# A change to a kernel

A Trainium2 kernel in raw Bass. Each change is traced through the code before it is run; then its result is given, and at the end why.

## The inputs

From the reference program:

~~~python
kernel_name = 'mk_adj_preln_d2_adj_r2_321b0d'
_drawn_inputs = setup_inputs
def setup_inputs(seed: int=0):
    np.random.seed(seed)
    _w = jnp.asarray
    def _rec_inputs():
        import jax
        import jax.numpy as jnp
        _gk = jax.random.key(seed)
        x = -0.0002928 + 1 * jax.random.normal(jax.random.fold_in(_gk, 1), (8, 1024, 128), jnp.float32)
        _a = jax.random.bernoulli(jax.random.fold_in(_gk, 2), 0.015625, (8, 1024, 1024))
        adj = _a.astype(jnp.int32)
        return (x, adj)
    x, adj = _rec_inputs()
    def _L0_gnn_setup():
        import jax, jax.numpy as jnp
        import numpy as np
        IN_F = 128
        OUT_F = 128
        ALPHA = 0.2
        def _xavier(key, shape, gain=1.414):
            fan_in, fan_out = (shape[0], shape[1])
            limit = gain * np.sqrt(6.0 / (fan_in + fan_out))
            return jax.random.uniform(key, shape, jnp.float32, -limit, limit)
        key = jax.random.key(seed)
        k1, k2, k3, k4 = jax.random.split(key, 4)
        B, N = (8, 1024)
        h = jax.random.normal(k1, (B, N, IN_F), jnp.float32)
        adj = jax.random.randint(k2, (B, N, N), 0, 2, jnp.int32)
        W = _xavier(k3, (IN_F, OUT_F))
        a = _xavier(k4, (2 * OUT_F, 1))
        return {'h': h, 'adj': adj, 'W': W, 'a': a}
    _L0_gnn_all = _L0_gnn_setup()
    _L0_gnn_in = {k: v for k, v in _L0_gnn_all.items() if k in ('W', 'a')}
    del _L0_gnn_all
    def _L1_gnn_setup():
        import jax, jax.numpy as jnp
        import numpy as np
        NEG_INF = -1000000000.0
        LEAKY_SLOPE = 0.2
        key = jax.random.key(seed)
        k1, k2, k3, k4 = jax.random.split(key, 4)
        B, N, D_in, D_out = (8, 1024, 128, 128)
        x = jax.random.normal(k1, (B, N, D_in), dtype=jnp.float32)
        adj_matrix = jax.random.randint(k2, (B, N, N), 0, 2, dtype=jnp.int32)
        W = jax.random.normal(k3, (D_out, D_in), dtype=jnp.float32) / np.sqrt(D_in)
        a = jax.random.normal(k4, (1, 2 * D_out), dtype=jnp.float32) / np.sqrt(2 * D_out)
        return {'x': x, 'adj_matrix': adj_matrix, 'W': W, 'a': a}
    _L1_gnn_all = _L1_gnn_setup()
    _L1_gnn_in = {k: v for k, v in _L1_gnn_all.items() if k in ('W', 'a')}
    del _L1_gnn_all
    return {'x': x, 'adj': adj, 'L0_gnn_W': _L0_gnn_in['W'], 'L0_gnn_a': _L0_gnn_in['a'], 'L1_gnn_W': _L1_gnn_in['W'], 'L1_gnn_a': _L1_gnn_in['a']}
def setup_inputs(seed=0):
    import zlib
    import numpy as np
    out = dict(_drawn_inputs(seed))
    spreads = {}
    factors = {}
    for name, (base, spread) in spreads.items():
        noise = np.random.default_rng([zlib.crc32(name.encode()), seed]).standard_normal(out[name].shape)
        drawn = base * np.exp(spread * noise) if base else spread * noise
        out[name] = jnp.asarray(drawn.astype(out[name].dtype))
    for name, factor in factors.items():
        out[name] = (out[name] * factor).astype(out[name].dtype)
    return out
~~~

## The kernel

This version passes the check below. Parts that the changes do not touch are left out, as marked.

~~~python
from contextlib import ExitStack
import concourse.bass as bass
from concourse import mybir
P = 128
F32 = mybir.dt.float32
I32 = mybir.dt.int32
ALU = mybir.AluOpType
ACT = mybir.ActivationFunctionType
AX_X = mybir.AxisListType.X
SLOPE = 0.2
EPS = 1e-5
EMPTY = 2.0 ** -112
Q_SCALE = 2.0 ** 80
def gat_two_layers(nc, x, adj, w0, w0t, a0, w1, w1t, a1, r_rows, out):
    B, T, _, N = adj.shape
    D = x.shape[2]
    C = D + 1
    E = D + 2
    BANK = 512
    NB = 3
    HALF = T // 2
    ADJ_SLOTS = 3
    LAST = 2 * B - 1
    LAST_SPLIT = T // 2
    WARM = (16, 4)
    EARLY_STATS = (1, 5, T)
    FIRST_PARTS = [(0, 1), (1, 2), (2, 4), (4, 6), (6, 8)]
    DRAIN = 2
    POOL_TILE = T
    bank_of = [(i // NB, i % NB) for i in range(T)]
    tiles_in = [NB, NB, T - 2 * NB]
    stages = [(l, b) for l in range(2) for b in range(B)]
    stage_of = {lb: n for n, lb in enumerate(stages)}
    SPREAD = (1,)
    last_parts = [(0, 3), (3, 5), (5, 6), (6, 7), (7, 8)]
    xv = x.rearrange("b (p t) d -> b p (t d)", t=T)
    ov = out.rearrange("b (p t) d -> b p (t d)", t=T)
    with ExitStack() as ctx:
        def sb(name, shape, dt=F32):
            return ctx.enter_context(nc.sbuf_tensor(name, shape, dt))
        def ps(name, shape):
            return ctx.enter_context(nc.psum_tensor(name, shape, F32))
        def sem(name):
            return ctx.enter_context(nc.semaphore(name))
# ... lines 45 to 58 left out
        shift = sb("shift", [P, T])
        between = sb("between", [P, T])
        vareps = sb("vareps", [P, T])
        rstd = sb("rstd", [P, T])
        rstd0 = sb("rstd0", [P, T])
        std0 = sb("std0", [P, T])
        q_rstd = sb("q_rstd", [P, T])
        xn = sb("xn", [P, T, D])
        hT = sb("hT", [P, T * P])
        hsums = sb("hsums", [P, 2, P])
        u_sums = sb("u_sums", [2, C])
        wh = sb("wh", [P, 2, T, C])
        ecol = sb("ecol", [P, T, 2])
        e_pair = sb("e_pair", [P, 2, T + 1])
        e_row = e_pair[:, 0, :]
        e2 = e_pair[:, 1, 0:T]
        emax = sb("emax", [P, 1])
        cmax = sb("cmax", [P, 1])
        zrow = sb("zrow", [P, T])
        from_max = sb("from_max", [P, T])
        sqr = sb("sqr", [P, 2, 3, T])
        row_r = sb("row_r", [P, 2, N])
        ROW = N + P
        in_row = sb("in_row", [P, ROW + 2 * C])
        row_parts = in_row[:, 0:ROW].rearrange("q (p t) -> q t p", t=T + 1)
        u_rows = in_row[:, ROW:ROW + 2 * C].rearrange("p (s c) -> p s c", s=2)
        uniform = sb("uniform", [P, 2, C])
        pbuf = sb("pbuf", [P, T, N])
        accs = sb("accs", [P, T, C])
        rec = sb("rec", [P, T])
        ex = sb("ex", [P, T, D])
        hp = accs[:, :, 0:D]
        acc = ps("acc", [P, NB, BANK])
        prj = ps("prj", [P, NB, BANK])
        tp = ps("tp", [P, 2 * BANK])
        HSUM0 = acc[:, NB - 1, 384:512]
        ROW0 = acc[:, 1, 0:P]
        WA = (prj[:, 0, 0:2], acc[:, 1, 0:2])
        UPAIR = tp[0:2, BANK:BANK + D]
        row_mem = nc.dram_tensor("row_mem", (ROW + 2 * C,), F32, kind="Internal").ap()
        TURNED = (tp[:, 0:2 * P], tp[:, BANK:BANK + 2 * P], acc[:, 1, 0:2 * P], acc[:, 2, 0:2 * P])
        USUM = prj[:, NB - 1, tiles_in[-1] * E:tiles_in[-1] * E + D]
        w_in = [sem(f"w_in{l}") for l in range(2)]
        x_half = sem("x_half")
        x_in = [sem(f"x_in{b}") for b in range(B)]
        adj_in = [[sem(f"adj_in{s}_{k}") for k in range(T // 2)] for s in range(ADJ_SLOTS)]
        out_stored = [sem(f"out_stored{b}") for b in range(B)]
        const_set = sem("const_set")
        sums_cleared = sem("sums_cleared")
        wa_done = [sem(f"wa_done{l}") for l in range(2)]
        wext_ready = [sem(f"wext_ready{l}") for l in range(2)]
        bn_half = sem("bn_half")
# ... lines 111 to 139 left out
        shift_ready = sem("shift_ready")
        xn_ready = sem("xn_ready")
        tr_done = sem("tr_done")
        hT_ready = sem("hT_ready")
        prj_done = sem("prj_done")
        e_copied = sem("e_copied")
        wh_ready = sem("wh_ready")
        emax_ready = sem("emax_ready")
        emax_spread = sem("emax_spread")
        cmax_ready = sem("cmax_ready")
        z_ready = sem("z_ready")
        args_ready = sem("args_ready")
        sqr_ready = sem("sqr_ready")
        q_ready = sem("q_ready")
        row_added = sem("row_added")
        row_sorted = sem("row_sorted")
        r_written = sem("r_written")
        row_in = sem("row_in")
        p_ready = sem("p_ready")
        p_used = sem("p_used")
        acc_done = sem("acc_done")
        acc_copied = sem("acc_copied")
        rec_ready = sem("rec_ready")
        hp_ready = sem("hp_ready")
        hp_free = sem("hp_free")
        ex_ready = sem("ex_ready")
        elu_ready = sem("elu_ready")
        x1_ready = sem("x1_ready")
        seeded_last = sem("seeded_last")
        last_ready = sem("last_ready")
        def x_at(b):
            s = b * T * D
            return x_sb[:, s:s + T * D]
        def x3_at(b):
            return x_at(b).rearrange("p (t d) -> p t d", t=T)
        def adj_at(n, t):
            s = ((n % ADJ_SLOTS) * T + t) * N
            return adj_sb[:, s:s + N]
        def pool_round(m):
            return m if m < 2 else m - 1
        def spread_rows(m):
            return len([k for k in SPREAD if k < m])
        def loaded_rows(m):
            return len([k for k in range(1, m + 1) if k not in SPREAD])
        def e_copies(m):
            return 3 * m + 3 if m < 2 else 2 * m + 4
        def written(m):
            return loaded_rows(m) + (m - 1) // 2
        def hsum_of(n):
            return hsums[:, (n // 2) % 2, n % 2:n % 2 + 1]
        def uniform_of(e):
            return uniform[:, e, :] if e < 2 else u_rows[:, e % 2, :]
        def xn_before(m):
            return T * m - HALF
        block = ctx.enter_context(nc.Block())
        @block.sync
        def _(sp):
            def load_x(b):
                sp.dma_start(x_at(b), xv[b]).then_inc(x_in[b], 16)
            def load_adj(n, k):
                if n >= ADJ_SLOTS:
                    sp.wait_ge(p_ready, T * (n - ADJ_SLOTS) + 2 * k + 2)
                s = ((n % ADJ_SLOTS) * T + 2 * k) * N
                sp.dma_start(adj_sb[:, s:s + 2 * N].rearrange("p (t n) -> p t n", t=2),
                             adj[stages[n][1], 2 * k:2 * k + 2].rearrange("t p n -> p t n")
                             ).then_inc(adj_in[n % ADJ_SLOTS][k], 16)
            def load_row(m):
                k = loaded_rows(m)
                sp.wait_ge(emax_ready, m + 1)
                if k > 1:
                    sp.wait_ge(row_in, 16 * (k - 1))
                sp.dma_start(row_mem[0:ROW].rearrange("(p t) -> p t", t=T + 1),
                             e_row).then_inc(r_written, 16)
                if m % 2 == 1:
                    sp.wait_ge(u_copied, m // 2)
                    sp.dma_start(row_mem[ROW:ROW + 2 * C].rearrange("(s c) -> s c", s=2),
                                 u_sums[:, :]).then_inc(r_written, 16)
                sp.wait_ge(r_written, 16 * written(m))
                if k > 1:
                    sp.wait_ge(row_sorted, k - 1)
                sp.wait_ge(acc_copied, NB * (m - 1))
                if m % 2 == 0:
                    sp.dma_start(in_row[:, 0:ROW], row_mem[0:ROW].partition_broadcast(P)
                                 ).then_inc(row_in, 16)
                else:
                    sp.dma_start(in_row[:, :], row_mem.partition_broadcast(P)).then_inc(row_in, 16)
            def store(b):
                sp.wait_ge(hp_free, stage_of[1, b] + 1)
                sp.dma_start(ov[b], x_at(b)).then_inc(out_stored[b], 16)
            sp.dma_start(x_sb[:, 0:HALF * D], xv[0][:, 0:HALF * D]).then_inc(x_half, 16)
            sp.dma_start(w_tr[:, 0, :], w0t).then_inc(wa_in, 16)
            sp.dma_start(a_cols[:, 0, :], a0).then_inc(wa_in, 16)
            sp.dma_start(w_ext[:, 0, 0:D], w0).then_inc(w_in[0], 16)
            load_x(1)
            for k in range(2):
# ... lines 235 to 254 left out
            for k, (lo, hi) in enumerate(last_parts):
                sp.wait_ge(last_ready, k + 1)
                sp.dma_start(ov[B - 1][:, lo * D:hi * D],
                             x_at(B - 1)[:, lo * D:hi * D]).then_inc(out_stored[B - 1], 16)
            for b in range(B):
                sp.wait_ge(out_stored[b], 16 * (len(last_parts) if b == B - 1 else 1))
        @block.gpsimd
        def _(pool):
            def centre(m):
                pool.wait_ge(bn_done, m + 1)
                nc.gpsimd.tensor_tensor(mean2[:, :], stats[:, :, 1], stats[:, :, 4],
                                        ALU.add).then_inc(pool_halves, 1)
                pool.wait_ge(pool_halves, 3 * pool_round(m))
                nc.gpsimd.tensor_scalar(negmean[:, :], mean2[:, :], -0.5, None,
                                        ALU.mult).then_inc(pool_means, 1)
            def variance(m):
                k = pool_round(m)
                pool.wait_ge(bn_done, m + 1)
                nc.gpsimd.tensor_tensor(mdiff[:, :], stats[:, :, 1], stats[:, :, 4],
                                        ALU.subtract).then_inc(pool_halves, 1)
                nc.gpsimd.tensor_tensor(m2sum[:, :], stats[:, :, 2], stats[:, :, 5],
                                        ALU.add).then_inc(pool_halves, 1)
                pool.wait_ge(pool_halves, 3 * k + 2)
                nc.gpsimd.tensor_tensor(between[:, :], mdiff[:, :], mdiff[:, :],
                                        ALU.mult).then_inc(pool_means, 1)
                nc.gpsimd.tensor_scalar(m2sum[:, :], m2sum[:, :], D * EPS, 4.0 / D, ALU.add,
                                        ALU.mult).then_inc(pool_means, 1)
                pool.wait_ge(pool_means, 3 * k + 2)
                nc.gpsimd.tensor_tensor(vareps[:, :], m2sum[:, :], between[:, :],
                                        ALU.add).then_inc(vareps_ready, 1)
            def normaliser(m):
                pool.wait_ge(vareps_ready, m + 1)
                if m > 1:
                    pool.wait_ge(xn_ready, xn_before(m))
                nc.gpsimd.tensor_tensor(rstd[:, :], vareps[:, :], neg_half[:, :],
                                        ALU.pow).then_inc(rstd_ready, 1)
                pool.wait_ge(rstd_ready, m)
                nc.gpsimd.tensor_tensor(shift[:, :], negmean[:, :], rstd[:, :],
                                        ALU.mult).then_inc(shift_ready, 1)
            def scale_wh_pool(m):
                pool.wait_ge(q_known, m + 1)
                nc.gpsimd.tensor_scalar(wh[:, m % 2, :, D], sqr[:, m % 2, 1, :], Q_SCALE, None,
                                        ALU.mult).then_inc(q_ready, 1)
                pool.wait_ge(q_ready, m + 1)
                for t in range(POOL_TILE, T):
                    k, s = bank_of[t]
                    nc.gpsimd.tensor_scalar(wh[:, m % 2, t, 0:D], prj[:, k, s * E:s * E + D],
                                            wh[:, m % 2, t, D:C], None,
                                            ALU.mult).then_inc(wh_ready, 1)
            nc.gpsimd.memset(ident[:, :], 0.0).then_inc(const_set, 1)
            pool.wait_ge(const_set, 1)
            nc.gpsimd.affine_select(out=ident[:, :], in_=ident[:, :],
                                    compare_op=ALU.not_equal, fill=1.0, base=0,
                                    pattern=[[-1, P]], channel_multiplier=1).then_inc(const_set, 1)
            nc.gpsimd.memset(neg_half[:, :], -0.5).then_inc(const_set, 1)
            nc.gpsimd.memset(uniform[:, :, D:C], EMPTY * N).then_inc(const_set, 1)
            nc.gpsimd.memset(u_sums[:, D:C], EMPTY * N).then_inc(const_set, 1)
            nc.gpsimd.memset(hsums[:, :, :], 0.0).then_inc(sums_cleared, 1)
            pool.wait_ge(const_set, 5)
            variance(0)
            pool.wait_ge(std0_ready, 1)
            pool.wait_ge(xn_ready, HALF)
            pool.wait_ge(xn_dve, HALF)
            for m in range(1, LAST + 1):
                if m != 2:
                    centre(m)
                    variance(m)
                normaliser(m)
                if m > 2:
                    scale_wh_pool(m - 1)
            scale_wh_pool(LAST)
        @block.scalar
        def _(act):
            def centre_first():
                act.wait_ge(mean0_ready, 1)
                src = x3_at(0)
                for t in range(HALF):
                    nc.scalar.activation(xn[:, t, :], src[:, t, :], ACT.Relu,
                                         bias=negmean[:, t:t + 1]).then_inc(xn_ready, 1)
            def copy_wa(l):
                act.wait_ge(wa_done[l], 1)
                nc.scalar.activation(w_ext[:, l, D:E], WA[l], ACT.Copy).then_inc(wext_ready[l], 1)
            def copy_hT_first(k):
                act.wait_ge(tr_pair, k + 1)
                nc.scalar.activation(hT[:, 2 * k * P:(2 * k + 2) * P], TURNED[k],
                                     ACT.Copy).then_inc(hT_pair if k < 2 else hT_ready, 1)
            def std_first():
                act.wait_ge(vareps_ready, 1)
                nc.scalar.activation(std0[:, :], vareps[:, :], ACT.Sqrt,
                                     scale=0.25).then_inc(std0_ready, 1)
            def load_table(func):
                nc.scalar.activation(act_gate[:, :], neg_half[:, 0:1], func, scale=-1.0)
            def copy_hsum_first():
                act.wait_ge(hsum_done, 1)
                act.wait_ge(sums_cleared, 1)
                nc.scalar.activation(hsum_of(0), HSUM0[:, 0:1], ACT.Copy).then_inc(hsum_ready, 1)
            def copy_row_first(h):
                if h == 0:
                    act.wait_ge(p_part, 3)
                else:
                    act.wait_ge(p_ready, 1)
                cols = slice(h * (N // 2), (h + 1) * (N // 2))
                nc.scalar.activation(row_r[:, 0, cols], tp[:, cols],
                                     ACT.Copy).then_inc(row0_ready, 1)
            def scale_wh_first(tiles):
                act.wait_ge(q_rstd_ready, 1)
                if tiles[-1] >= 2 * NB:
                    act.wait_ge(e_copied, 3)
                for t in tiles:
                    k, s = bank_of[t]
                    nc.scalar.activation(wh[:, 0, t, 0:D], prj[:, k, s * E:s * E + D], ACT.Copy,
                                         scale=q_rstd[:, t:t + 1]).then_inc(wh_ready, 1)
            def normalise(m, tiles=range(T)):
                if tiles[0] == 0:
                    act.wait_ge(tr_done, m)
                    act.wait_ge(shift_ready, m)
                    nc.scalar.activation(act_gate[:, :], shift[:, 0:1], ACT.Copy)
                src = x3_at(stages[m][1])
                for t in tiles:
                    nc.scalar.activation(xn[:, t, :], src[:, t, :], ACT.Identity,
                                         bias=shift[:, t:t + 1],
                                         scale=rstd[:, t:t + 1]).then_inc(xn_ready, 1)
            def copy_hT(m):
                act.wait_ge(tr_done, m + 1)
                if m // 2 == 2:
                    act.wait_ge(prj_done, 2)
                elif m // 2 > 2:
                    act.wait_ge(upair_done, m // 2 - 2)
                nc.scalar.activation(hT[:, :], tp[:, :], ACT.Relu, scale=2.0,
                                     accum_out=hsum_of(m)).then_inc(hT_ready, 1)
            def exps(m):
# ... lines 386 to 393 left out
                if m > 0:
                    act.wait_ge(q_known, m + 1)
                    nc.scalar.mul(wh[:, m % 2, :, D], sqr[:, m % 2, 1, :],
                                  Q_SCALE).then_inc(q_ready, 1)
            def exps_later(m):
                act.wait_ge(args_ready, m + 1)
                nc.scalar.activation(sqr[:, m % 2, 1, :], from_max[:, :], ACT.Exp,
                                     scale=SLOPE).then_inc(q_known, 1)
                nc.scalar.activation(sqr[:, m % 2, 0, :], from_max[:, :], ACT.Exp,
                                     scale=1.0 - SLOPE).then_inc(sqr_ready, 1)
            def scale_wh(m, tiles=range(T)):
                act.wait_ge(q_ready, m + 1)
                for t in tiles:
                    k, s = bank_of[t]
                    nc.scalar.activation(wh[:, m % 2, t, 0:D], prj[:, k, s * E:s * E + D],
                                         ACT.Copy,
                                         scale=wh[:, m % 2, t, D:C]).then_inc(wh_ready, 1)
            def copy_row(m):
                k = spread_rows(m)
                for h in range(2):
                    act.wait_ge(row_spread, 2 * k + h + 1)
                    cols = slice(h * (N // 2), (h + 1) * (N // 2))
                    nc.scalar.activation(row_r[:, m % 2, cols], tp[:, cols],
                                         ACT.Copy).then_inc(row_copied, 1)
            def make_row(m):
                k = loaded_rows(m)
                act.wait_ge(row_in, 16 * k)
                act.wait_ge(cmax_ready, m + 1)
                act.wait_ge(p_ready, T * (m - 1))
                nc.scalar.activation(row_r[:, m % 2, :].rearrange("q (t p) -> q t p", t=T),
                                     row_parts[:, 0:T, :], ACT.Relu,
                                     bias=cmax[:, 0:1]).then_inc(row_added, 1)
                act.wait_ge(row_added, k)
                nc.scalar.activation(row_r[:, m % 2, :], row_r[:, m % 2, :], ACT.Exp,
                                     scale=SLOPE - 1.0).then_inc(row_sorted, 1)
            def scale_accs(e):
                act.wait_ge(rec_ready, e + 1)
                for t in range(T):
                    op = nc.scalar.activation(hp[:, t, :], hp[:, t, :], ACT.Copy,
                                              scale=rec[:, t:t + 1])
                op.then_inc(hp_ready, 1)
            def elu_exp(e):
                l, b = stages[e]
                act.wait_ge(hp_ready, e + 1)
                if b > 0:
                    act.wait_ge(x1_ready, b)
                nc.scalar.activation(ex[:, :, :], hp, ACT.Exp).then_inc(ex_ready, 1)
                act.wait_ge(ex_ready, b + 1)
                nc.scalar.activation(ex[:, :, :], ex[:, :, :], ACT.Relu, bias=1.0,
                                     scale=-1.0).then_inc(elu_ready, 1)
            def seed_last():
                act.wait_ge(wh_ready, T * LAST + T)
                act.wait_ge(e_copied, e_copies(LAST))
                act.wait_ge(row_in, 16 * loaded_rows(LAST))
                for k in range(len(last_parts) - NB):
                    nc.scalar.activation(prj[:, k, 0:C], uniform_of(LAST), ACT.Copy).then_inc(seeded_last, 1)
            half = slice(HALF * D, T * D)
            nc.scalar.dma_start(x_sb[:, half], xv[0][:, half]).then_inc(x_in[0], 16)
# ... lines 452 to 473 left out
            scale_wh_first(range(T - 1, T))
            normalise(2, range(6))
            exps(1)
            normalise(2, range(6, T))
            copy_row(1)
            scale_wh(1)
            copy_hT(2)
            for n in range(1, LAST + 1):
                elu = stages[n - 1][0] == 0
                if n == LAST:
                    seed_last()
                scale_accs(n - 1)
                if n < LAST:
                    if elu:
                        elu_exp(n - 1)
                    if n + 2 <= LAST:
                        normalise(n + 2)
                    exps_later(n + 1)
                    make_row(n + 1)
                    scale_wh(n + 1, range(POOL_TILE))
                if n + 2 <= LAST:
                    copy_hT(n + 2)
        @block.vector
        def _(dve):
            def means_first(lo, hi, k):
                nc.vector.tensor_tensor(mean2[:, lo:hi], stats[:, lo:hi, 1], stats[:, lo:hi, 4],
                                        ALU.add).then_inc(mean0_sum, 1)
                dve.wait_ge(mean0_sum, k + 1)
                nc.vector.tensor_scalar(negmean[:, lo:hi], mean2[:, lo:hi], -0.5, None,
                                        ALU.mult).then_inc(mean0_ready, 1)
            def statistics_first():
                src = x3_at(0)
                dve.wait_ge(x_half, 16)
                nc.vector.memset(gate[:, :], 0.0)
                for t in range(HALF):
                    st = nc.vector.bn_stats(stats[:, t, :], src[:, t, :])
                st.then_inc(bn_half, 1)
# ... lines 511 to 520 left out
                for t in range(HALF, T):
                    nc.vector.tensor_scalar(xn[:, t, :], src[:, t, :], negmean[:, t:t + 1], 0.0,
                                            ALU.add, ALU.max).then_inc(xn_dve, 1)
            def statistics_second(tiles):
                src = x3_at(1)
                if tiles[0] == 0:
                    dve.wait_ge(x_in[1], 16)
                    dve.wait_ge(pool_halves, 2)
                    nc.vector.memset(gate[:, :], 0.0)
                for t in tiles:
                    st = nc.vector.bn_stats(stats[:, t, :], src[:, t, :])
                if tiles[-1] == T - 1:
                    st.then_inc(bn_done, 1)
            def statistics(m):
                l, b = stages[m]
                if l:
                    dve.wait_ge(x1_ready, b + 1)
                else:
                    dve.wait_ge(x_in[b], 16)
                dve.wait_ge(vareps_ready, m)
                nc.vector.memset(gate[:, :], 0.0)
                src = x3_at(b)
                for t in range(T):
                    st = nc.vector.bn_stats(stats[:, t, :], src[:, t, :])
                st.then_inc(bn_done, 1)
            def moments(m):
                dve.wait_ge(bn_done, m + 1)
                dve.wait_ge(shift_ready, m - 1)
                nc.vector.tensor_tensor(mdiff[:, :], stats[:, :, 1], stats[:, :, 4],
                                        ALU.subtract).then_inc(halves_done, 1)
                nc.vector.scalar_tensor_tensor(m2sum[:, :], stats[:, :, 2], D * EPS, stats[:, :, 5],
                                               ALU.add, ALU.add).then_inc(halves_done, 1)
                nc.vector.tensor_tensor(mean2[:, :], stats[:, :, 1], stats[:, :, 4],
                                        ALU.add).then_inc(halves_done, 1)
                dve.wait_ge(halves_done, 3)
                nc.vector.tensor_tensor(between[:, :], mdiff[:, :], mdiff[:, :],
                                        ALU.mult).then_inc(mean_ready, 1)
                nc.vector.tensor_scalar(negmean[:, :], mean2[:, :], -0.5, None,
                                        ALU.mult).then_inc(mean_ready, 1)
                dve.wait_ge(mean_ready, 2)
                nc.vector.scalar_tensor_tensor(vareps[:, :], m2sum[:, :], 4.0 / D, between[:, :],
                                               ALU.mult, ALU.add).then_inc(vareps_ready, 1)
            def copy_e_first():
                dve.wait_ge(prj_done, 1)
                dve.wait_ge(rstd0_ready, 1)
                for lo, hi, k0, k1 in ((0, 2 * NB, 0, 2), (2 * NB, T, 2, NB)):
# ... lines 567 to 569 left out
                    nc.vector.tensor_tensor(
                        ecol[:, lo:hi, :].rearrange("p (b s) e -> p b s e", b=k1 - k0), raw,
                        by.unsqueeze(3).to_broadcast([P, k1 - k0, w, 2]),
                        ALU.mult).then_inc(e_copied, 1)
                dve.wait_ge(e_copied, 2)
                nc.vector.tensor_reduce(emax[:, :], ecol[:, :, 1], AX_X, ALU.max).then_inc(emax_ready, 1)
            def uniform_first():
                dve.wait_ge(usum_done, 1)
                nc.vector.tensor_scalar(uniform[:, 0, 0:D], USUM, EMPTY, None,
                                        ALU.mult).then_inc(e_copied, 1)
            def copy_e(m):
                dve.wait_ge(prj_done, m + 1)
                full = prj[:, 0:2, 0:NB * E].rearrange("p b (s e) -> p b s e", e=E)[:, :, :, D:E]
                nc.vector.tensor_copy(ecol[:, 0:2 * NB, :].rearrange("p (b s) e -> p b s e", b=2),
                                      full).then_inc(e_copied, 1)
                part = prj[:, 2, 0:tiles_in[2] * E].rearrange("p (s e) -> p s e", e=E)[:, :, D:E]
                nc.vector.tensor_copy(ecol[:, 2 * NB:T, :], part).then_inc(e_copied, 1)
                nc.vector.tensor_scalar(uniform[:, m, 0:D], USUM, EMPTY, None,
                                        ALU.mult).then_inc(e_copied, 1)
                dve.wait_ge(e_copied, e_copies(m))
                nc.vector.tensor_reduce(emax[:, :], ecol[:, :, 1], AX_X, ALU.max).then_inc(emax_ready, 1)
            def copy_e_later(m):
                dve.wait_ge(prj_done, m + 1)
                full = prj[:, 0:2, 0:NB * E].rearrange("p b (s e) -> p b s e", e=E)[:, :, :, D:E]
                nc.vector.tensor_copy(e_pair[:, :, 0:2 * NB].rearrange("p e (b s) -> p b s e", b=2),
                                      full).then_inc(e_copied, 1)
                part = prj[:, 2, 0:tiles_in[2] * E].rearrange("p (s e) -> p s e", e=E)[:, :, D:E]
                nc.vector.tensor_copy(e_pair[:, :, 2 * NB:T].rearrange("p e t -> p t e"),
                                      part).then_inc(e_copied, 1)
                dve.wait_ge(e_copied, e_copies(m))
                nc.vector.tensor_reduce(e_row[:, T:T + 1], e2, AX_X,
                                        ALU.max).then_inc(emax_ready, 1)
            def copy_u(n):
                k = n // 2
                dve.wait_ge(upair_done, k)
                if k > 1:
                    dve.wait_ge(r_written, 16 * written(n - 1))
                nc.vector.tensor_scalar(u_sums[:, 0:D], UPAIR, EMPTY, None,
                                        ALU.mult).then_inc(u_copied, 1)
            def exp_args_first():
                dve.wait_ge(emax_spread, 1)
                nc.vector.tensor_reduce(cmax[:, :], tp[:, 0:P], AX_X, ALU.max).then_inc(cmax_ready, 1)
                dve.wait_ge(cmax_ready, 1)
                nc.vector.tensor_scalar(zrow[:, :], ecol[:, :, 0], cmax[:, 0:1], 0.0, ALU.add,
                                        ALU.max).then_inc(z_ready, 1)
                nc.vector.tensor_scalar(from_max[:, :], ecol[:, :, 1], cmax[:, 0:1], None,
                                        ALU.subtract).then_inc(args_ready, 1)
            def exp_args(m):
                dve.wait_ge(emax_spread, m + 1)
                nc.vector.tensor_reduce(cmax[:, :], tp[:, 0:P], AX_X, ALU.max).then_inc(cmax_ready, 1)
                dve.wait_ge(cmax_ready, m + 1)
                nc.vector.tensor_scalar(zrow[:, :], ecol[:, :, 0], cmax[:, 0:1], 0.0, ALU.add,
                                        ALU.max).then_inc(z_ready, 1)
                nc.vector.tensor_scalar(from_max[:, :], ecol[:, :, 1], cmax[:, 0:1], None,
                                        ALU.subtract).then_inc(args_ready, 1)
            def exp_args_later(m):
                dve.wait_ge(row_in, 16 * loaded_rows(m))
                nc.vector.tensor_reduce(cmax[:, :], row_parts[:, T, :], AX_X,
                                        ALU.max).then_inc(cmax_ready, 1)
                dve.wait_ge(cmax_ready, m + 1)
                nc.vector.tensor_scalar(from_max[:, :], e2, cmax[:, 0:1], None,
                                        ALU.subtract).then_inc(args_ready, 1)
            def masks_first():
                dve.wait_ge(adj_in[0][0], 16)
                dve.wait_ge(sqr_ready, 1)
                for q, (lo, hi) in enumerate(FIRST_PARTS):
                    cols = slice(lo * P, hi * P)
                    if lo in (0, 1, HALF):
                        dve.wait_ge(r_spread, (0, 1, HALF).index(lo) + 1)
                    nc.vector.scalar_tensor_tensor(
                        pbuf[:, 0, cols], ROW0 if lo == 0 else tp[:, cols], sqr[:, 0, 0, 0:1], adj_at(0, 0)[:, cols],
                        ALU.max, ALU.min).then_inc(p_part if hi < T else p_ready, 1)
                for h in range(2):
                    cols = slice(h * (N // 2), (h + 1) * (N // 2))
                    dve.wait_ge(row0_ready, h + 1)
                    nc.vector.scalar_tensor_tensor(
                        pbuf[:, 1, cols], row_r[:, 0, cols], sqr[:, 0, 0, 1:2],
                        adj_at(0, 1)[:, cols],
                        ALU.max, ALU.min).then_inc(p_part if h == 0 else p_ready, 1)
            def masks(n, tiles):
                for t in tiles:
                    dve.wait_ge(adj_in[n % ADJ_SLOTS][t // 2], 16 * (n // ADJ_SLOTS + 1))
                    if n == 0:
                        dve.wait_ge(row0_ready, 2)
                    elif t == 0:
                        dve.wait_ge(p_used, n)
                        if n in SPREAD:
                            dve.wait_ge(row_copied, 2 * spread_rows(n) + 2)
                        else:
                            dve.wait_ge(row_sorted, loaded_rows(n))
                    nc.vector.scalar_tensor_tensor(pbuf[:, t, :], row_r[:, n % 2, :],
                                                   sqr[:, n % 2, 0, t:t + 1], adj_at(n, t),
                                                   ALU.max, ALU.min).then_inc(p_ready, 1)
            def copy_acc(e, k):
                if k == 0 and e > 0:
                    dve.wait_ge(hp_free, e)
                if k == 0 and e > 1:
                    dve.wait_ge(row_in, 16 * loaded_rows(e + 1 - e % 2))
                dve.wait_ge(acc_done, NB * e + k + 1)
                w = tiles_in[k]
                nc.vector.tensor_tensor(
                    accs[:, k * NB:k * NB + w, :],
                    acc[:, k, 0:w * C].rearrange("p (s c) -> p s c", c=C),
                    uniform_of(e).unsqueeze(1).to_broadcast([P, w, C]),
                    ALU.add).then_inc(acc_copied, 1)
            def take_acc(e):
                for k in range(NB):
                    copy_acc(e, k)
                dve.wait_ge(acc_copied, NB * e + NB)
                nc.vector.reciprocal(rec[:, :], accs[:, :, D]).then_inc(rec_ready, 1)
            def add_elu(b):
                e = stage_of[0, b]
                dve.wait_ge(elu_ready, b + 1)
                nc.vector.scalar_tensor_tensor(ex[:, :, :], hp, 0.0, ex[:, :, :], ALU.max,
                                               ALU.subtract).then_inc(hp_free, 1)
            def add_x(b):
                e = stage_of[0, b]
                dve.wait_ge(hp_free, e + 1)
                nc.vector.tensor_tensor(x3_at(b), x3_at(b), ex[:, :, :],
                                        ALU.add).then_inc(x1_ready, 1)
            def add_hp(b):
                e = stage_of[1, b]
                dve.wait_ge(hp_ready, e + 1)
                nc.vector.tensor_tensor(x3_at(b), hp, x3_at(b), ALU.add).then_inc(hp_free, 1)
            def last():
                x_out = x3_at(B - 1)
                for k, (lo, hi) in enumerate(last_parts):
                    dve.wait_ge(acc_done, NB * LAST + k + 1)
                    w = hi - lo
                    if k < NB:
                        nc.vector.tensor_tensor(
                            accs[:, lo:hi, :],
                            acc[:, k, 0:w * C].rearrange("p (s c) -> p s c", c=C),
                            uniform_of(LAST).unsqueeze(1).to_broadcast([P, w, C]),
                            ALU.add).then_inc(acc_copied, 1)
                        dve.wait_ge(acc_copied, NB * LAST + k + 1)
                        sums, den = accs[:, lo:hi, 0:D], accs[:, lo:hi, D]
# ... lines 707 to 717 left out
            statistics_second(range(EARLY_STATS[0]))
            dve.wait_ge(tr_done, 1)
            nc.vector.tensor_copy(hT[:, 6 * P:T * P], TURNED[3]).then_inc(hT_dve, 1)
            dve.wait_ge(std0_ready, 1)
# ... lines 722 to 727 left out
            nc.vector.scalar_tensor_tensor(q_rstd[:, :], sqr[:, 0, 1, :], Q_SCALE, rstd0[:, :],
                                           ALU.mult, ALU.mult).then_inc(q_rstd_ready, 1)
            nc.vector.tensor_scalar(wh[:, 0, :, D], sqr[:, 0, 1, :], Q_SCALE, None,
                                    ALU.mult).then_inc(q_ready, 1)
            masks_first()
            masks(0, (2,))
# ... lines 734 to 738 left out
            copy_e(1)
            masks(0, (6,))
            exp_args(1)
            masks(0, (7,))
            statistics(3)
            for n in range(1, LAST):
                l, b = stages[n - 1]
                masks(n, range(DRAIN))
                take_acc(n - 1)
                copy_e_later(n + 1)
                if n % 2 == 0:
                    copy_u(n)
                masks(n, range(DRAIN, 6))
                if l == 0:
                    add_elu(b)
                    masks(n, (6,))
                    add_x(b)
                    exp_args_later(n + 1)
                    masks(n, (7,))
                else:
                    add_hp(b)
                    masks(n, (6,))
                    exp_args_later(n + 1)
                    masks(n, (7,))
                if n + 3 <= LAST:
                    statistics(n + 3)
            masks(LAST, range(DRAIN))
            take_acc(LAST - 1)
            masks(LAST, range(DRAIN, 5))
            add_hp(B - 2)
            masks(LAST, (5, 6, 7))
            last()
        @block.tensor
        def _(pe):
            def keep_warm(count):
                for _ in range(count):
                    nc.tensor.transpose(acc[:, 0, 0:P], ident[:, :], ident[:, :])
            def project_a(l):
                if l == 0:
                    pe.wait_ge(wa_in, 32)
                else:
                    pe.wait_ge(w_in[l], 48)
                nc.tensor.matmul(WA[l], w_tr[:, l, :], a_cols[:, l, :], start=True, stop=True,
                                 skip_group_check=True).then_inc(wa_done[l], 1)
            def turn(t):
                return nc.tensor.transpose(tp[:, t * P:(t + 1) * P], xn[:, t, :], ident[:, :])
            def turn_pair(k):
                for t in (2 * k, 2 * k + 1):
                    if t < HALF:
                        pe.wait_ge(xn_ready, t + 1)
                    else:
                        pe.wait_ge(xn_dve, t - HALF + 1)
                    mm = nc.tensor.transpose(TURNED[k][:, (t % 2) * P:(t % 2 + 1) * P], xn[:, t, :],
                                             ident[:, :])
                mm.then_inc(tr_pair if k < 3 else tr_done, 1)
            def transposes(m):
                if m == 1:
                    pe.wait_ge(p_ready, 1)
                    pe.wait_ge(row0_ready, 2)
                elif m - 1 in SPREAD:
                    pe.wait_ge(row_copied, 2 * spread_rows(m))
                pe.wait_ge(xn_ready, xn_before(m + 1))
                if m > 3:
                    pe.wait_ge(u_copied, (m - 2) // 2)
                for t in range(T):
                    mm = turn(t)
                mm.then_inc(tr_done, 1)
            def project_first(tiles):
                if tiles[0] == 0:
# ... lines 808 to 822 left out
            def hsum_first(tiles):
                pe.wait_ge(rstd0_ready, 1)
                for t in tiles:
                    mm = nc.tensor.matmul(HSUM0, xn[:, t, :],
                                          rstd0[:, t:t + 1].to_broadcast([P, P]), start=(t == 0),
                                          stop=True, skip_group_check=True)
                if tiles[-1] == T - 1:
                    mm.then_inc(hsum_done, 1)
            def usum_first():
                pe.wait_ge(hsum_ready, 1)
                nc.tensor.matmul(USUM, hsum_of(0).to_broadcast([P, P]), w_ext[:, 0, 0:D],
                                 start=False, stop=True,
                                 skip_group_check=True).then_inc(usum_done, 1)
            def project(m):
                l = stages[m][0]
                pe.wait_ge(hT_ready, m + 1)
                pe.wait_ge(wh_ready, T * m)
                if m == 1:
                    pe.wait_ge(e_copied, 3)
# ... lines 842 to 851 left out
            def usum_pair(n):
                pe.wait_ge(hT_ready, n + 2)
                pe.wait_ge(sums_cleared, 1)
                nc.tensor.matmul(tp[:, BANK:BANK + D], hsums[:, (n // 2) % 2, :],
                                 w_ext[:, stages[n][0], 0:D], start=True, stop=True,
                                 skip_group_check=True).then_inc(upair_done, 1)
            def spread_emax(m):
                pe.wait_ge(emax_ready, m + 1)
                nc.tensor.transpose(tp[:, 0:P], emax[:, 0:1].to_broadcast([P, P]),
                                    ident[:, :]).then_inc(emax_spread, 1)
            def spread_r_first():
                pe.wait_ge(r_known, 1)
                pe.wait_ge(wext_ready[1], 1)
                nc.tensor.transpose(ROW0, sqr[:, 0, 2, 0:1].to_broadcast([P, P]),
                                    ident[:, :]).then_inc(r_spread, 1)
                for t in range(T):
                    mm = nc.tensor.transpose(tp[:, t * P:(t + 1) * P],
                                             sqr[:, 0, 2, t:t + 1].to_broadcast([P, P]), ident[:, :])
                    if t % 4 == 3:
                        mm.then_inc(r_spread, 1)
            def spread_r(m):
                pe.wait_ge(r_known, m + 1)
                for t in range(T):
                    mm = nc.tensor.transpose(tp[:, t * P:(t + 1) * P],
                                             sqr[:, m % 2, 2, t:t + 1].to_broadcast([P, P]),
                                             ident[:, :])
                    if t % 4 == 3:
                        mm.then_inc(row_spread, 1)
            def place(n, i):
                if n < LAST:
                    return bank_of[i]
                return next((k, i - lo) for k, (lo, hi) in enumerate(last_parts) if lo <= i < hi)
            def sum_at(k, s):
                bank = acc[:, k, :] if k < NB else prj[:, k - NB, :]
                return bank[:, s * C:(s + 1) * C]
            first_parts = [lo for lo, _ in FIRST_PARTS]
            def attend(n, tiles):
                for t in tiles:
                    if n == 0:
                        pe.wait_ge(q_ready, 1)
                        pe.wait_ge(wh_ready, t + 1)
                    elif t == 0:
                        pe.wait_ge(wh_ready, T * n + T)
                    in_parts = n == 0 and t < 2
                    if not in_parts:
# ... lines 897 to 921 left out
            def attend_last():
                for k, (lo, hi) in enumerate(last_parts):
                    for t in range(LAST_SPLIT, T):
                        if k == 0:
                            pe.wait_ge(p_ready, T * LAST + t + 1)
                        for i in range(lo, hi):
                            mm = nc.tensor.matmul(sum_at(k, i - lo), pbuf[:, t, i * P:(i + 1) * P],
                                                  wh[:, LAST % 2, t, :], start=False,
                                                  stop=(t == T - 1), skip_group_check=True)
                    mm.then_inc(acc_done, 1)
# ... lines 932 to 970 left out
def kernel(x, adj, L0_gnn_W, L0_gnn_a, L1_gnn_W, L1_gnn_a):
# ... lines 972 to 986 left out
    for name, a in ins.items():
        a = np.ascontiguousarray(a)
        arrays[f"in_{name}"] = a
        aps.append(nc.dram_tensor(f"in_{name}", a.shape, mybir.dt.from_np(a.dtype),
                                  kind="ExternalInput").ap())
    r_rows = nc.dram_tensor("r_rows", (t, P), F32, kind="Internal").ap()
    res = nc.dram_tensor("out_x", x.shape, F32, kind="ExternalOutput").ap()
# ... lines 994 to 997 left out
~~~

## The check

Each version is built for the chip and then run in the instruction-level simulator with its race detector on. The run must end, and the outputs must be finite and agree with the reference within bounds. A version can fail by a data race, a semaphore race, a deadlock, NaN or inf, wrong values, a read of memory that it has not written, or a refusal by the build. The simulator fills memory that was never written with NaN and refuses most reads of bytes that still belong to an earlier tile.

## Change 1, to the kernel above

~~~diff
--- before.py
+++ after.py
@@ -26,7 +26,7 @@
     EARLY_STATS = (1, 5, T)
     FIRST_PARTS = [(0, 1), (1, 2), (2, 4), (4, 6), (6, 8)]
     DRAIN = 2
-    POOL_TILE = T
+    POOL_TILE = 5
     bank_of = [(i // NB, i % NB) for i in range(T)]
     tiles_in = [NB, NB, T - 2 * NB]
     stages = [(l, b) for l in range(2) for b in range(B)]
@@ -78,10 +78,10 @@
         from_max = sb("from_max", [P, T])
         sqr = sb("sqr", [P, 2, 3, T])
         row_r = sb("row_r", [P, 2, N])
-        ROW = N + P
-        in_row = sb("in_row", [P, ROW + 2 * C])
-        row_parts = in_row[:, 0:ROW].rearrange("q (p t) -> q t p", t=T + 1)
-        u_rows = in_row[:, ROW:ROW + 2 * C].rearrange("p (s c) -> p s c", s=2)
+        in_emax = sb("in_emax", [P, P])
+        in_row = sb("in_row", [P, N + 2 * C])
+        row_by_node = in_row[:, 0:N]
+        u_rows = in_row[:, N:N + 2 * C].rearrange("p (s c) -> p s c", s=2)
         uniform = sb("uniform", [P, 2, C])
         pbuf = sb("pbuf", [P, T, N])
         accs = sb("accs", [P, T, C])
@@ -95,7 +95,8 @@
         ROW0 = acc[:, 1, 0:P]
         WA = (prj[:, 0, 0:2], acc[:, 1, 0:2])
         UPAIR = tp[0:2, BANK:BANK + D]
-        row_mem = nc.dram_tensor("row_mem", (ROW + 2 * C,), F32, kind="Internal").ap()
+        emax_mem = nc.dram_tensor("emax_mem", (P, 1), F32, kind="Internal").ap()
+        row_mem = nc.dram_tensor("row_mem", (N + 2 * C,), F32, kind="Internal").ap()
         TURNED = (tp[:, 0:2 * P], tp[:, BANK:BANK + 2 * P], acc[:, 1, 0:2 * P], acc[:, 2, 0:2 * P])
         USUM = prj[:, NB - 1, tiles_in[-1] * E:tiles_in[-1] * E + D]
         w_in = [sem(f"w_in{l}") for l in range(2)]
@@ -155,6 +156,9 @@
         row_sorted = sem("row_sorted")
         r_written = sem("r_written")
         row_in = sem("row_in")
+        emax_written = sem("emax_written")
+        emax_in = sem("emax_in")
+        xn_pool = sem("xn_pool")
         p_ready = sem("p_ready")
         p_used = sem("p_used")
         acc_done = sem("acc_done")
@@ -190,7 +194,7 @@
         def uniform_of(e):
             return uniform[:, e, :] if e < 2 else u_rows[:, e % 2, :]
         def xn_before(m):
-            return T * m - HALF
+            return T * min(m, 3) - HALF + POOL_TILE * max(m - 3, 0)
         block = ctx.enter_context(nc.Block())
         @block.sync
         def _(sp):
@@ -207,19 +211,25 @@
                 k = loaded_rows(m)
                 sp.wait_ge(emax_ready, m + 1)
                 if k > 1:
+                    sp.wait_ge(emax_in, 16 * (k - 1))
                     sp.wait_ge(row_in, 16 * (k - 1))
-                sp.dma_start(row_mem[0:ROW].rearrange("(p t) -> p t", t=T + 1),
-                             e_row).then_inc(r_written, 16)
+                sp.dma_start(emax_mem[:, :], e_row[:, T:T + 1]).then_inc(emax_written, 16)
+                sp.dma_start(row_mem[0:N].rearrange("(p t) -> p t", t=T),
+                             e_row[:, 0:T]).then_inc(r_written, 16)
                 if m % 2 == 1:
                     sp.wait_ge(u_copied, m // 2)
-                    sp.dma_start(row_mem[ROW:ROW + 2 * C].rearrange("(s c) -> s c", s=2),
+                    sp.dma_start(row_mem[N:N + 2 * C].rearrange("(s c) -> s c", s=2),
                                  u_sums[:, :]).then_inc(r_written, 16)
+                sp.wait_ge(emax_written, 16 * k)
+                sp.wait_ge(cmax_ready, m)
+                sp.dma_start(in_emax[:, :], emax_mem.rearrange("p o -> (p o)").partition_broadcast(P)
+                             ).then_inc(emax_in, 16)
                 sp.wait_ge(r_written, 16 * written(m))
                 if k > 1:
                     sp.wait_ge(row_sorted, k - 1)
                 sp.wait_ge(acc_copied, NB * (m - 1))
                 if m % 2 == 0:
-                    sp.dma_start(in_row[:, 0:ROW], row_mem[0:ROW].partition_broadcast(P)
+                    sp.dma_start(row_by_node, row_mem[0:N].partition_broadcast(P)
                                  ).then_inc(row_in, 16)
                 else:
                     sp.dma_start(in_row[:, :], row_mem.partition_broadcast(P)).then_inc(row_in, 16)
@@ -291,16 +301,18 @@
                 pool.wait_ge(rstd_ready, m)
                 nc.gpsimd.tensor_tensor(shift[:, :], negmean[:, :], rstd[:, :],
                                         ALU.mult).then_inc(shift_ready, 1)
-            def scale_wh_pool(m):
+            def normalise_pool(m):
+                pool.wait_ge(shift_ready, m)
+                pool.wait_ge(tr_done, m)
+                src = x3_at(stages[m][1])
+                for t in range(POOL_TILE, T):
+                    nc.gpsimd.tensor_scalar(xn[:, t, :], src[:, t, :], rstd[:, t:t + 1],
+                                            shift[:, t:t + 1], ALU.mult,
+                                            ALU.add).then_inc(xn_pool, 1)
+            def last_column(m):
                 pool.wait_ge(q_known, m + 1)
                 nc.gpsimd.tensor_scalar(wh[:, m % 2, :, D], sqr[:, m % 2, 1, :], Q_SCALE, None,
                                         ALU.mult).then_inc(q_ready, 1)
-                pool.wait_ge(q_ready, m + 1)
-                for t in range(POOL_TILE, T):
-                    k, s = bank_of[t]
-                    nc.gpsimd.tensor_scalar(wh[:, m % 2, t, 0:D], prj[:, k, s * E:s * E + D],
-                                            wh[:, m % 2, t, D:C], None,
-                                            ALU.mult).then_inc(wh_ready, 1)
             nc.gpsimd.memset(ident[:, :], 0.0).then_inc(const_set, 1)
             pool.wait_ge(const_set, 1)
             nc.gpsimd.affine_select(out=ident[:, :], in_=ident[:, :],
@@ -321,8 +333,9 @@
                     variance(m)
                 normaliser(m)
                 if m > 2:
-                    scale_wh_pool(m - 1)
-            scale_wh_pool(LAST)
+                    normalise_pool(m)
+                    last_column(m - 1)
+            last_column(LAST)
         @block.scalar
         def _(act):
             def centre_first():
@@ -421,7 +434,8 @@
                 act.wait_ge(cmax_ready, m + 1)
                 act.wait_ge(p_ready, T * (m - 1))
                 nc.scalar.activation(row_r[:, m % 2, :].rearrange("q (t p) -> q t p", t=T),
-                                     row_parts[:, 0:T, :], ACT.Relu,
+                                     row_by_node[:, :].rearrange("q (p t) -> q t p", t=T),
+                                     ACT.Relu,
                                      bias=cmax[:, 0:1]).then_inc(row_added, 1)
                 act.wait_ge(row_added, k)
                 nc.scalar.activation(row_r[:, m % 2, :], row_r[:, m % 2, :], ACT.Exp,
@@ -489,8 +503,9 @@
                     if n + 2 <= LAST:
                         normalise(n + 2)
                     exps_later(n + 1)
+                    scale_wh(n + 1, range(T // 2))
                     make_row(n + 1)
-                    scale_wh(n + 1, range(POOL_TILE))
+                    scale_wh(n + 1, range(T // 2, T))
                 if n + 2 <= LAST:
                     copy_hT(n + 2)
         @block.vector
@@ -623,8 +638,8 @@
                 nc.vector.tensor_scalar(from_max[:, :], ecol[:, :, 1], cmax[:, 0:1], None,
                                         ALU.subtract).then_inc(args_ready, 1)
             def exp_args_later(m):
-                dve.wait_ge(row_in, 16 * loaded_rows(m))
-                nc.vector.tensor_reduce(cmax[:, :], row_parts[:, T, :], AX_X,
+                dve.wait_ge(emax_in, 16 * loaded_rows(m))
+                nc.vector.tensor_reduce(cmax[:, :], in_emax[:, :], AX_X,
                                         ALU.max).then_inc(cmax_ready, 1)
                 dve.wait_ge(cmax_ready, m + 1)
                 nc.vector.tensor_scalar(from_max[:, :], e2, cmax[:, 0:1], None,
@@ -751,15 +766,14 @@
                 masks(n, range(DRAIN, 6))
                 if l == 0:
                     add_elu(b)
+                    exp_args_later(n + 1)
                     masks(n, (6,))
                     add_x(b)
-                    exp_args_later(n + 1)
                     masks(n, (7,))
                 else:
                     add_hp(b)
-                    masks(n, (6,))
                     exp_args_later(n + 1)
-                    masks(n, (7,))
+                    masks(n, (6, 7))
                 if n + 3 <= LAST:
                     statistics(n + 3)
             masks(LAST, range(DRAIN))
@@ -792,6 +806,8 @@
                                              ident[:, :])
                 mm.then_inc(tr_pair if k < 3 else tr_done, 1)
             def transposes(m):
+                if m > 2:
+                    pe.wait_ge(xn_pool, (T - POOL_TILE) * (m - 2))
                 if m == 1:
                     pe.wait_ge(p_ready, 1)
                     pe.wait_ge(row0_ready, 2)
~~~

### Trace

1. The diff, hunk by hunk, without judgement.
- `POOL_TILE = 5`, formerly `T` = 8.
- `in_emax` [128,128] is new. `in_row` shrinks to N + 2C columns, and `row_by_node` and `u_rows` are re-cut from it.
- `emax_mem` is a new DRAM tensor and `row_mem` shrinks.
- Semaphores `emax_written`, `emax_in` and `xn_pool` are new.
- `xn_before` now counts 5 per stage beyond m = 3.
- `load_row` moves the maxima and the row by separate DMAs.
- GpSimd's `scale_wh_pool` becomes `normalise_pool` (writes `xn` tiles 5..7) plus `last_column`, and its main loop calls both.
- `make_row` reads `row_by_node`.
- ScalarE's loop splits `scale_wh` around `make_row`.
- `exp_args_later` waits on `emax_in`, reads `in_emax`, and is called earlier on VectorE.
- `transposes` waits on `xn_pool` for m > 2.

2. `POOL_TILE` and its users. In the old code `range(POOL_TILE, T)` was `range(8, 8)`, empty, so GpSimd scaled nothing and no PSUM operand was ever issued there. The loop that read `prj` on GpSimd is now gone, so GpSimd gains no PSUM access. The remaining users are `xn_before`, `normalise_pool` and the `xn_pool` wait. ScalarE's `scale_wh` calls now cover tiles 0..3 and 4..7, so `wh_ready` still gains 8 per stage.

3. Space: `in_emax` adds 512 bytes per partition and `in_row` loses 512 bytes. Growth is nil.

4. Is the new maxima path filled before it is read? `e_row[:, T:T+1]` is written by `copy_e_later`, which increments `emax_ready`, and SP waits `emax_ready` m + 1. The store to `emax_mem` increments `emax_written`. SP waits `16 * k`, then broadcasts to `in_emax` and increments `emax_in`. At m = 2, k = 1, so 16; at m = 3, k = 2, so 32. The next store waits `emax_in` 16(k-1), and the next broadcast waits `cmax_ready` m, meaning the reduce of stage m-1 has completed. Write and read are ordered in both directions.

5. `exp_args_later` no longer waits `row_in`. Can `copy_e_later(m + 1)` then overwrite `e_pair` while the DMA to `row_mem` still reads it? In trip n, `masks(n, range(DRAIN))` precedes `copy_e_later(n + 1)`, and its t = 0 waits `row_sorted` at `loaded_rows(n)`. That follows `row_in` for stage n, which follows `r_written`. At n = 1 no earlier row was loaded by this path. `cmax` is guarded by the same wait, since `make_row(n)` must finish first.

6. Does the earlier `exp_args_later` close a cycle with the adjacency loads on SP? Its emission point moves from after mask 6 to before it, so `p_ready` at that point is 8n + 6 rather than 8n + 7. `load_adj` waits on even counts, `2 * k + 2`: 8n + 6 is met at both points, 8n + 8 at neither. SP's call order is left out, but no printed adjacency threshold lies between the two places. The `u_copied` wait at odd m is met by `copy_u(m - 1)`, earlier in the same VectorE trip.

7. `make_row` and the split `scale_wh`. The row is stored as (p t) with t = 8 and read back as `q (p t) -> q t p`, shape [128, 8, 128], the same as the output view. `scale_wh(n + 1, range(T // 2))` waits `q_ready`, which `last_column` supplies after `exps_later`, earlier on ScalarE. The old `wh` half was last read by `attend(n - 1)`, whose completion `scale_accs(n - 1)` already required through `rec_ready`.

8. Does `normalise_pool` before `last_column` stall GpSimd? `normalise_pool(3)` waits `tr_done` 3, and `last_column(2)` follows. ScalarE already waits `tr_done` 3 in `normalise(3)` before `exps_later(2)` produces `q_known`. GpSimd's added wait is one the chain already contained.

9. Who writes `xn` tiles 5..7 for m ≥ 3? GpSimd does: `for t in range(POOL_TILE, T)` writes `xn[:, t, :]` for t = 5, 6, 7. Does ScalarE stop at tile 5? Its definition is `def normalise(m, tiles=range(T))`, and the loop still calls `normalise(n + 2)` with no tile argument. Neither line is changed. So at n = 1, ScalarE writes `xn[:, 0..7, :]` for m = 3, and GpSimd writes `xn[:, 5..7, :]` for m = 3.

10. Does anything order those writes? ScalarE waits `tr_done` 3 and `shift_ready` 3. GpSimd waits `shift_ready` 3 and `tr_done` 3. Both are released by the same two events; neither waits for the other's `xn_ready` or `xn_pool` of that stage. ScalarE's tile 5 and GpSimd's tile 5 cover the same 128 partitions and the same bytes with no path between them. The Trainium skill's architecture overview states that engines run in parallel, synchronise only through semaphores, and that unsynchronised access to the same memory is a real hazard. This is a write-write race on every schedule, even though both compute rstd·x + shift.

11. The counts disagree as well. `xn_ready` stands at 4 + 8 + 8 = 20 after m = 2, equal to `xn_before(3)` = 24 - 4. Stage 3 then adds 8, reaching 28.
- `transposes(3)` waits `xn_before(4)` = 20 + 5 = 25, met after ScalarE's tile 4. With `xn_pool` ≥ 3, TensorE may read tiles 5..7 while ScalarE is still writing them.
- `normaliser(4)` also waits only 25, so GpSimd may overwrite `rstd` while ScalarE reads columns 5..7.
- `transposes(4)` waits 30, met at ScalarE's second tile of stage 4 (28 + 2), so tiles 2..4 are not guarded.
- `transposes(5)` waits 35, below the 36 present after stage 4, so no tile of stage 5 is waited for on ScalarE.
- At the last stage, m = 15: the wait is 20 + 5·13 = 85, while 20 + 8·12 = 116 stands before it starts.

12. Operand legality of `normalise_pool`: `xn`, x, `rstd` and `shift` all lie in SBUF, with [128,1] scalars of one dtype, and the op reads and writes its own partitions. Nothing here touches PSUM.

13. Weighing. The maxima path, the row layout, the queue order and the space close. The handover of tiles 5..7 is only half made: GpSimd takes them, but ScalarE still runs `range(T)`. The unordered double write of `xn` at stage 3 comes first and depends on no timing. The short `xn_ready` waits then add further races between ScalarE and TensorE and over `rstd`, with stale values possible later. The waits are satisfied too early rather than never, so a hang is not expected. The forecast is a data race on `xn[:, 5:8, :]` between ScalarE's `normalise(3)` and GpSimd's `normalise_pool(3)`.

Verdict before the run: it fails with a data race (chance of passing: 3 in 100).

### Result

The version failed with a data race.

~~~text
RaceCondition: Single-core race (core 0)
WRITE(xn) without proper synchronization with prior op WRITE(xn) which is Pool instruction #37, but this WRITE is only synchronized with Pool instructions through #36.
Prior Instruction I-453 :  PL TensorScalarPtr wait:S[tr_done]>=3 out=[dt.float32@xn_set+640:[[1024, 128], [1, 128]]] in=[dt.float32@x_sb_set+3712:[[8192, 128], [1, 128]], dt.float32@rstd_set+5:[[8, 128], [1, 1]], dt.float32@shift_set+5:[[8, 128], [1, 1]]] op0=AluOpType.mult reverse0=False op1=AluOpType.add reverse1=False apply_transpose=False is_tensor_scalar_addr=False is_scalar_tensor_tensor=False is_tensor_tensor_scan=False negate_second_output=False  update:S[xn_pool]++1
Current Instruction I-868 : ACT Activation out=[dt.float32@xn_set+640:[[1024, 128], [1, 128]]] in=[dt.float32@x_sb_set+3712:[[8192, 128], [1, 128]], dt.float32@shift_set+5:[[8, 128], [1, 1]], dt.float32@rstd_set+5:[[8, 128], [1, 1]], 0] func=ActivationFunctionType.Identity  update:S[xn_ready]++1
~~~

## Trying a fix

Steps 9 and 10 found it: Pool I-453 and ACT I-868 both write `xn` at offset 640, tile 5, in stage 3. The call `normalise(n + 2)` must stop at `POOL_TILE`, which also supplies the counts whose mismatch step 11 lists.

~~~diff
--- before.py
+++ after.py
@@ -502,5 +502,5 @@
                         elu_exp(n - 1)
                     if n + 2 <= LAST:
-                        normalise(n + 2)
+                        normalise(n + 2, range(POOL_TILE))
                     exps_later(n + 1)
                     scale_wh(n + 1, range(T // 2))
~~~

ScalarE then writes tiles 0..4 and GpSimd 5..7 from stage 3 on, so `xn_ready` reaches 25, 30 and so on, exactly `xn_before`. GpSimd's own reads of `rstd` finish before `normaliser(m)` rewrites it, because `centre(m)` waits for a later Pool instruction through `pool_halves`. Stage 2 keeps all eight tiles on ScalarE. The remaining risk is a fault in the new maxima path or in left-out lines; the printed waits close. Chance of passing: 88 in 100.

The patched version passed the check.

The patched version passed in the simulator with the race detector on; it was not run on a chip. The patch cures the fault: tiles 0 to 4 and 5 to 7 of `xn` now have one writer each from stage 3 on. It adds no wait and gives up no part of the change. The count of 20 before stage 3 rests in part on left-out lines, since the call that normalises stage 1 is not printed.

## Why change 1 failed

The rule is the Trainium skill's architecture overview: unsynchronised access by two engines to the same memory is a real hazard. Before the change, ScalarE alone wrote these tiles from stage 3 on. A chip can be harmed too (not run): `transposes(5)` waits for 35 where 36 already stand, so by the printed waits TensorE may read stage 5's tiles 0 to 4 before ScalarE writes them.

The trace in hindsight. Steps 9 and 10 decided it.

Step 11 is false in "GpSimd may overwrite `rstd` while ScalarE reads columns 5..7", and step 13 repeats it. Before `normaliser(4)`, GpSimd runs `last_column(2)`, which waits for `q_known` 3. ScalarE's FIFO supplies that in `exps_later(2)`, after `normalise(3)`; that the first two counts come from `exps` is likely, since those lines are left out.

The other counts of step 11 recompute: 20, 25, 28, 30, 35 against 36, and 85 against 116. The short TensorE waits were a second fault, which no run showed by itself; the patched version lacks it, since 20 + 5 per stage gives exactly 25, 30, 35 and 85.

Step 6 rests partly on SP's left-out call order. The pass settles, for the simulator, the questions of steps 4 to 8.

To carry over. When a change hands part of a tile loop to another engine, check that the old engine's call, default arguments included, drops exactly those tiles or that a wait orders the two writers, and that its semaphore gains the count the rewritten waits assume.
